# A change to a kernel

A Trainium2 kernel in raw Bass. Each change is traced through the code before it is run; then its result is given, and at the end why.

## The inputs

From the reference program:

~~~python
kernel_name = 'mk_gnn_ffn_d1_gnn_r8_4ae0c5'
~~~

The reference program's inputs, by name, type and shape:

~~~text
x: float32 [12500, 256]
src: int32 [200000]
dst: int32 [200000]
L0_gnn_W1: float32 [256, 512]
L0_gnn_b1: float32 [512]
L0_gnn_W2: float32 [512, 256]
L0_gnn_b2: float32 [256]
L0_gnn_gamma: float32 [256]
L0_gnn_beta: float32 [256]
L0_ffn_W_gat: float32 [256, 16]
L0_ffn_att_src: float32 [4, 4]
L0_ffn_att_dst: float32 [4, 4]
L0_ffn_b_gat: float32 [16]
L0_ffn_ln_gamma: float32 [16]
L0_ffn_ln_beta: float32 [16]
L0_ffn_W1: float32 [4, 256, 512]
L0_ffn_b1: float32 [4, 512]
L0_ffn_W2: float32 [4, 512, 256]
L0_ffn_b2: float32 [4, 256]
L0_ffn_edge_index: int32 [2, 131072]
~~~

## The kernel

This version passes the check below. Parts that the changes do not touch are left out, as marked.

~~~python
import numpy as np
import concourse.bass as bass
from concourse import mybir
from contextlib import ExitStack
F32 = mybir.dt.float32
BF16 = mybir.dt.bfloat16
I32 = mybir.dt.int32
U32 = mybir.dt.uint32
ALU = mybir.AluOpType
ACT = mybir.ActivationFunctionType
AX = mybir.AxisListType
P = 128
N = 12500
D = 256
NW = (N + P - 1) // P
NP = NW * P
LASTROWS = N - (NW - 1) * P
KC = D // P
E_GNN = 200000
# ... lines 20 to 23 left out
ROW = HG + 2 * HEADS
# ... lines 25 to 31 left out
def tiles_bound(edges):
    most = (edges + NW * (P - 1)) // P
    return (most + 7) // 8 * 8
# ... lines 35 to 66 left out
def past(k, least):
    return type(k) is not int or k >= least
def more(k, ahead, n):
    return type(k) is not int or k + ahead < n
class Signals:
    def __init__(self, nc):
        self.nc, self.taken = nc, []
    def enter_context(self, handle):
        self.taken.append(handle)
        return handle
# ... lines 77 to 80 left out
class Steps:
    def __init__(self, eng, sem):
        self.eng, self.sem, self.n = eng, sem, 0
# ... lines 84 to 86 left out
    def settle(self):
        self.eng.wait_ge(self.sem, self.n)
# ... lines 89 to 91 left out
def window_values(nc, row, start, count, engine):
    return nc.values_load_multi_w_load_instructions(
        row[0:1, bass.ds(start, count)], engines=[engine], min_val=0, max_val=NW - 1,
        skip_runtime_bounds_check_because="the table is clamped to the last window")[1]
def inverse_root(nc, dve, me, v, root, inv, s_ask, s_root, n):
    dve.sem_inc(s_ask)
# ... lines 98 to 106 left out
def make_consts(nc, ctx, sems):
    def sb(name, shape, dt):
        return ctx.enter_context(nc.sbuf_tensor(name, shape, dt))
# ... lines 110 to 114 left out
        "before": sb("before", [P, P], BF16), "notbefore": sb("notbefore", [P, P], BF16),
# ... lines 116 to 119 left out
    s_io = c["sems"].enter_context(nc.alloc_semaphore("c_iota"))
    s_set = c["sems"].enter_context(nc.alloc_semaphore("c_set"))
    s_sel = c["sems"].enter_context(nc.alloc_semaphore("c_sel"))
# ... lines 123 to 145 left out
        def _(dve):
            for name, v in (("ident", 0.0), ("ident_b", 0.0), ("before", 0.0), ("notbefore", 1.0),
                            ("upto", 0.0), ("ones", 1.0), ("ones_b", 1.0)):
                nc.vector.memset(c[name][:, :], v).then_inc(s_set, 1)
            nc.vector.memset(c["pick"][:, :, :], 0.0).then_inc(s_set, 1)
            nc.vector.memset(c["zeros_b"][:, :], 0.0)
            dve.wait_ge(s_io, 1)
            nc.vector.tensor_copy(c["iota_f"][:, :], c["iota_i"][:, :])
            nc.vector.tensor_copy(c["iota_b"][:, :], c["iota_i"][:, :])
    return c
class Placement:
    def __init__(self, nc, c, ps, tag, ctx, cols, listed, win_b, rec):
        self.nc, self.c, self.nb, self.listed, self.win_b, self.rec = nc, c, cols // B, listed, win_b, rec
        def sb(name, shape, dt):
            return ctx.enter_context(nc.sbuf_tensor(tag + name, shape, dt))
        def sem(name):
            return c["sems"].enter_context(nc.alloc_semaphore(tag + name))
        self.place = ps[:, 2, 0:B * NB_W].rearrange("p (j w) -> p j w", w=NB_W)
        self.hot = sb("hot_w", [P, 2, B, NB_W], BF16)
# ... lines 165 to 178 left out
    def vector(self, dve, k, i, s, first):
# ... lines 180 to 184 left out
        v.tensor_tensor(self.picked[:, :, :], self.place, self.hot[:, s, :, :], ALU.mult).then_inc(self.s_read, 1)
# ... lines 186 to 191 left out
        v.tensor_copy(self.ring[:, s, :, :], self.rec[:, bass.ds(k * B, B), :]).then_inc(self.s_pos, 1)
    def tensor(self, pe, k, s):
        mm, hot, c = self.nc.tensor.matmul, self.hot, self.c
        def add(to, n, lhs, j):
            return mm(self.place[:, to:to + n, :], lhs, hot[:, s, j:j + 1, :].to_broadcast([P, n, NB_W]) if n > 1
                      else hot[:, s, j:j + 1, :], start=False, stop=True, skip_group_check=True)
# ... lines 198 to 207 left out
    def gpsimd(self, pool, k, s):
        pool.wait_ge(self.s_pos, k + 1)
        pool.sem_inc(self.s_tick)
        for j in range(B):
            self.nc.gpsimd.indirect_dma_start(
                out=self.listed, out_offset=bass.IndirectOffsetOnAxis(ap=self.pos[:, s, j:j + 1], axis=0),
                in_=self.ring[:, s, j, :], in_offset=None,
                bounds_check=self.listed.shape[0] - 1, oob_is_err=False).then_inc(self.s_sc[s], 16)
# ... lines 216 to 227 left out
def window_row(nc, c, dve, pe, ps, ntb, after, s_row, s_rowd, s_win, win_row):
    chunk = 416
    row = ps[:, 3, :]
    assert ntb % chunk == 0
    if pe:
        pe.wait_ge(s_row, 1)
    for q in range(ntb // chunk):
        at = slice(q * chunk, (q + 1) * chunk)
        if pe:
            if q:
                pe.wait_ge(s_win, q)
            nc.tensor.matmul(row[:, 0:chunk], c["ones"][0:NW, :], after[0:NW, at], start=True, stop=True).then_inc(s_rowd, 1)
        else:
            dve.wait_ge(s_rowd, q + 1)
            nc.vector.tensor_scalar(win_row[0:1, at], row[0:1, 0:chunk], float(NW - 1), None, ALU.min).then_inc(s_win, 1)
SR = E_FFN // P
MERGED = E_FFN + P * P
SC = (E_FFN + N + P - 1) // P
# ... lines 246 to 251 left out
def count_degrees(nc, c, ps, dst, deg, windows_fall):
# ... lines 253 to 256 left out
    with ExitStack() as ctx:
        def sb(name, shape, dt):
            return ctx.enter_context(nc.sbuf_tensor("d_" + name, shape, dt))
        def sem(name):
            return c["sems"].enter_context(nc.alloc_semaphore("d_" + name))
        dst_i = sb("dst", [P, cols], I32)
        part = sb("part", [P, cols], I32)
        nxt = sb("next", [P, 1], I32)
        win = sb("win", [P, cols], BF16)
        lo = sb("lo", [P, cols], BF16)
# ... lines 267 to 271 left out
        hist, small = ps[:, 0, :], ps[:, 1, :]
        s_pad, s_ld, s_dve, s_hot, s_hist, s_sum, s_fall, s_falls = (
            sem(x) for x in ("pad", "ld", "dve", "hot", "hist", "sum", "fall", "falls"))
        with nc.Block() as block:
            @block.sync
            def _(sp):
                sp.wait_ge(s_pad, 1)
                load_edges(sp, dst_i, dst, E_GNN, s_ld)
                with nc.allow_non_contiguous_dma(reason="one edge of each partition"):
                    sp.dma_start(nxt[0:P - 1, :], bass.AP(tensor=dst.tensor, offset=cols0,
                                                          ap=[[cols0, P - 1], [1, 1]])).then_inc(s_ld, 16)
            @block.vector
            def _(dve):
# ... lines 285 to 288 left out
                dve.sem_inc(s_pad)
# ... lines 290 to 300 left out
                dve.sem_inc(s_fall)
# ... lines 302 to 315 left out
            def _(pe):
                pe.wait_ge(s_fall, 1)
                nc.tensor.matmul(small[:, 4:6], c["ones_b"][:, :], fall_b[:, :], start=True, stop=True).then_inc(s_falls, 1)
                nc.tensor.matmul(hist[:, 0:NW], c["zeros_b"][:, :], c["zeros_b"][:, 0:NW], start=True, stop=False)
                def both(k, i, s, first, last):
                    pe.wait_ge(s_hot, k + 1)
                    for j in range(CB):
                        m = nc.tensor.matmul(hist[:, 0:NW], hot_lo[:, s, j, :], hot_w[:, s, j, :], start=False,
                                             stop=last and j == CB - 1)
                    m.then_inc(s_hist, 1)
                pairs(pe, nb, both)
                pe.wait_ge(s_hist, nb)
                pe.sem_inc(s_sum)
# ... lines 329 to 331 left out
def sort_edges(nc, c, ps, src, dst, merged, idx, same, ends, dst_hi, dst_lo):
    head, head_row, dst0, whole = ends
    with ExitStack() as ctx:
        def sb(name, shape, dt=F32):
            return ctx.enter_context(nc.sbuf_tensor("q_" + name, shape, dt))
        def sem(name):
            return c["sems"].enter_context(nc.alloc_semaphore("q_" + name))
        dst_i = sb("dst", [P, SR], I32)
        src_i = sb("src", [P, SR], I32)
        X = sb("X", [P, 2, SR])
        loops = sb("loops", [P, SR])
        node_i = sb("node", [P, SR], I32)
# ... lines 344 to 352 left out
        part = sb("part", [P, SC], I32)
# ... lines 354 to 358 left out
        TU = ps[:, 4:6, :].rearrange("p b (c q) -> p (b c) q", q=P)
        UN = ps[:, 6, 0:P]
        s_io, s_ld, s_dve, s_turn, s_t, s_list, s_out, s_key, s_up = (
            sem(x) for x in ("io", "ld", "dve", "turn", "t", "list", "out", "key", "up"))
        blocks = SR // P
        turns = 2 * (ALL_BITS - FREE_BITS)
        with nc.Block() as block:
            @block.sync
            def _(sp):
                sp.dma_start(dst_i[:, :], dst.rearrange("(p n) -> p n", n=SR)).then_inc(s_ld, 16)
                sp.dma_start(src_i[:, :], src.rearrange("(p n) -> p n", n=SR)).then_inc(s_ld, 16)
                sp.wait_ge(s_list, 1)
                sp.dma_start(merged[0:E_FFN].rearrange("(p n) -> p n", n=SR), X[:, 0, :]).then_inc(s_out, 16)
                sp.dma_start(merged[E_FFN:MERGED].rearrange("(p n) -> p n", n=P), UT[:, 0, :]).then_inc(s_out, 16)
                sp.wait_ge(s_out, 32)
                sp.dma_start(key[:, :], merged[0:SC * P].bitcast(I32).rearrange("(p n) -> p n", n=SC)).then_inc(s_key, 16)
            @block.gpsimd
            def _(pool):
                nc.gpsimd.iota(node_i[:, :], [[-1, SR]], base=E_FFN - 1, channel_multiplier=-SR).then_inc(s_io, 1)
                nc.gpsimd.iota(own_i[:, :], [[0, 1]], base=0, channel_multiplier=1).then_inc(s_io, 1)
# ... lines 379 to 416 left out
            def _(dve):
# ... lines 418 to 474 left out
                for k in range(FREE_BITS + 1, ALL_BITS + 1):
                    b = k - 1 - FREE_BITS
                    me.link(v.tensor_scalar(X[:, 0, :], X[:, at, :], turn_sign[:, b:b + 1], None, ALU.mult))
                    dve.sem_inc(s_turn)
# ... lines 479 to 482 left out
                    dve.sem_inc(s_turn)
# ... lines 484 to 488 left out
                dve.sem_inc(s_turn)
# ... lines 490 to 492 left out
                dve.sem_inc(s_turn)
                dve.wait_ge(s_up, turns + 2)
                last = TU[:, :, P - 16:P - 8].rearrange("q c p -> q p c")
# ... lines 496 to 504 left out
                dve.sem_inc(s_turn)
# ... lines 506 to 508 left out
                dve.sem_inc(s_turn)
# ... lines 510 to 515 left out
                dve.sem_inc(s_list)
# ... lines 517 to 528 left out
def group_edges(nc, c, ps, deg, src, dst, pairs_list, src_rows, dst_rows):
# ... lines 530 to 532 left out
    with ExitStack() as ctx:
        def sb(name, shape, dt):
            return ctx.enter_context(nc.sbuf_tensor("r_" + name, shape, dt))
        def sem(name):
            return c["sems"].enter_context(nc.alloc_semaphore("r_" + name))
# ... lines 538 to 550 left out
        s_pad, s_ld, s_tail, s_dve, s_cnt, s_base, s_listed, s_back, s_split, s_rows = (
            sem(x) for x in ("pad", "ld", "tail", "dve", "cnt", "base", "listed", "back", "split", "rows"))
        with nc.Block() as block:
            @block.sync
            def _(sp):
                sp.wait_ge(s_pad, 1)
                load_edges(sp, dst_i, dst, edges, s_ld)
                sp.dma_start(pairs_list[edges:cols0 * P, :].rearrange("(a n) c -> a (n c)", a=1),
                             tail[:, 0:cols0 * P - edges, :].rearrange("a n c -> a (n c)")).then_inc(s_tail, 16)
                sp.wait_ge(s_listed, 1)
                sp.dma_start(back[:, :, :], pairs_list.rearrange("(p n) c -> p n c", p=P)).then_inc(s_back, 16)
                sp.wait_ge(s_split, 1)
                sp.dma_start(src_rows.rearrange("r n -> (r n)").rearrange("(p n) -> p n", p=P), split[:, 0, :]).then_inc(s_rows, 16)
                sp.dma_start(dst_rows.rearrange("r n -> (r n)").rearrange("(p n) -> p n", p=P), split[:, 1, :]).then_inc(s_rows, 16)
                sp.wait_ge(s_rows, 32)
            @block.scalar
            def _(act):
                act.wait_ge(s_pad, 1)
                load_edges(act, src_i, src, edges, s_ld)
            @block.gpsimd
            def _(pool):
                pool.wait_ge(s_tail, 16)
                pairs(pool, cols // B, lambda k, i, s, first, last: pl.gpsimd(pool, k, s))
                pl.settle(pool)
                pool.sem_inc(s_listed)
            @block.vector
            def _(dve):
# ... lines 578 to 584 left out
                dve.sem_inc(s_pad)
# ... lines 586 to 595 left out
                dve.sem_inc(s_base)
                pairs(dve, cols // B, lambda k, i, s, first, last: pl.vector(dve, k, i, s, first))
# ... lines 598 to 600 left out
            def _(pe):
                nc.tensor.matmul(ps[:, 0, 0:NW], c["ones"][:, :], deg[:, :], start=True, stop=True).then_inc(s_cnt, 1)
                pe.wait_ge(s_base, 1)
                pl.start(base_r)
                pairs(pe, cols // B, lambda k, i, s, first, last: pl.tensor(pe, k, s))
def copy_rows(nc, c, src, dst, src_rows, dst_rows):
    edges = E_GNN
    flat = columns_of(edges) * P
    with nc.sbuf_tensor("w_tail", [1, 2, P], I32) as tail:
        s_tail = c["sems"].enter_context(nc.alloc_semaphore("w_tail"))
        s_rows = c["sems"].enter_context(nc.alloc_semaphore("w_rows"))
        with nc.Block() as block:
            @block.vector
            def _(dve):
                nc.vector.memset(tail[:, 0, :], 0).then_inc(s_tail, 1)
                nc.vector.memset(tail[:, 1, :], 2 * NW * P).then_inc(s_tail, 1)
            @block.sync
            def _(sp):
                sp.wait_ge(s_tail, 2)
                for n, (a, rows) in enumerate(((src, src_rows), (dst, dst_rows))):
                    to = rows.rearrange("r n -> (r n)")
                    sp.dma_start(to[0:edges].rearrange("(a n) -> a n", a=16),
# ... lines 623 to 629 stand in the diff
        def sb(name, shape, dt=F32):
            return ctx.enter_context(nc.sbuf_tensor("t_" + name, shape, dt))
        def sem(name):
            return c["sems"].enter_context(nc.alloc_semaphore("t_" + name))
        count_r = sb("count_r", [P, NW])
        some = sb("some", [P, NW])
        ends_e = sb("ends_e", [P, NW])
        whole = sb("whole", [P, NW], I32)
        first_r = sb("first_r", [P, NW])
# ... lines 639 to 644 left out
        own_i = sb("own_i", [P, blocks], I32)
        own = sb("own", [P, blocks])
        wide = sb("wide", [P, blocks, NW])
        wide2 = sb("wide2", [P, blocks, NW])
        win_c = sb("win_c", [P, blocks])
        node_c = sb("node_c", [P, blocks])
        row_c = sb("row_c", [P, blocks])
        row_i = sb("row_i", [P, blocks], U32)
        step_i = sb("step_i", [P, ntb], I32)
        step_f = sb("step_f", [P, ntb])
        after = sb("after", [P, ntb])
        got = sb("got", [P, 2, blocks, P], I32)
        back_f = sb("back_f", [P, 2, 2, P])
        turned = ps[:, 4:6, 0:2 * P].rearrange("p s (f q) -> p s f q", q=P)
# ... lines 659 to 665 stand in the diff
                nc.gpsimd.iota(own_i[:, :], [[P, blocks]], base=0, channel_multiplier=1).then_inc(s_iota, 1)
                pool.wait_ge(s_rowi, 1)
                for b in range(blocks):
                    for n, rows in enumerate((src_rows, dst_rows)):
                        nc.gpsimd.indirect_dma_start(
                            out=got[:, n, b, :], out_offset=None, in_=rows,
                            in_offset=bass.IndirectOffsetOnAxis(ap=row_i[:, b:b + 1], axis=0),
                            bounds_check=columns_of(E_GNN) - 1, oob_is_err=False).then_inc(s_got, 16)
            @block.vector
            def _(dve):
                me = Steps(dve, s_dve)
                v = nc.vector
                def by_step(x):
                    return x[:, None, :].to_broadcast([P, blocks, NW])
                def by_window(x):
                    return x[:, :, None].to_broadcast([P, blocks, NW])
# ... lines 682 to 687 left out
                for x, y in ((first_r, 0.0), (last_r, -1.0)):
                    me.link(v.tensor_scalar(whole[:, :], (first_r if x is first_r else ends_e)[:, :], y, 0.0, ALU.add, ALU.max))
# ... lines 690 to 696 left out
                dve.sem_inc(s_ends)
# ... lines 698 to 707 left out
                dve.sem_inc(s_rowi)
# ... lines 709 to 712 left out
                v.tensor_scalar(after[0:NW, :], step_f[0:NW, :], ends[0:NW, 0:1], None, ALU.is_ge).then_inc(s_row, 1)
                window_row(nc, c, dve, None, ps, ntb, after, s_row, s_rowd, s_win, win_row)
                dve.wait_ge(s_got, 32 * blocks)
                for b in range(blocks):
# ... lines 717 to 723 left out
                    v.tensor_copy(lo_f[:, b * P:(b + 1) * P], turned[:, b % 2, 1, :]).then_inc(s_out, 1)
            @block.tensor
            def _(pe):
                nc.tensor.matmul(ps[:, 0, 0:NW], c["ones"][:, :], deg[:, :], start=True, stop=True).then_inc(s_cnt, 1)
                pe.wait_ge(s_ends, 1)
                nc.tensor.matmul(small[0:NW, 1:2], ends_r[0:1, :], c["ones"][0:1, 0:1], start=True, stop=True).then_inc(s_endc, 1)
                window_row(nc, c, None, pe, ps, ntb, after, s_row, s_rowd, s_win, win_row)
                for b in range(blocks):
                    pe.wait_ge(s_bf, b + 1)
                    if b >= 2:
                        pe.wait_ge(s_out, b - 1)
                    for f in range(2):
                        m = nc.tensor.transpose(turned[:, b % 2, f, :], back_f[:, b % 2, f, :], c["ident"][:, :])
                    m.then_inc(s_tr, 1)
# ... lines 738 to 763 left out
def square_rows(nc, act, Z, junk, rstd, s_sub, s_each, s_sq):
    def rows(k, i, s, first, last):
        if not first:
            act.wait_ge(s_each, k - 1)
        nc.scalar.activation(junk[:, s, :], Z[:, bass.ds(k, 1), :].rearrange("p a d -> p (a d)"), ACT.Square,
                             accum_out=rstd[:, bass.ds(k, 1)]).then_inc(s_each, 1)
    window_pairs(act, s_sub, rows)
    act.wait_ge(s_each, NW)
    act.sem_inc(s_sq)
def node_rows(dram, w0, n):
    return dram[w0 * P:(w0 + n) * P, :].rearrange("(w p) d -> p w d", p=P)
def first_norm(nc, c, x, Z, deg, dinv, table):
    with ExitStack() as ctx:
        def sem(name):
            return c["sems"].enter_context(nc.alloc_semaphore("n1_" + name))
# ... lines 779 to 781 left out
        inv = ctx.enter_context(nc.sbuf_tensor("n1_inv", [P, NW], F32))
        junk = ctx.enter_context(nc.sbuf_tensor("n1_junk", [P, 2, D], F32))
        s_ask, s_root = sem("ask"), sem("root")
        s_pad, s_dve, s_sub, s_each, s_sq, s_z, s_t = (
            sem(n) for n in ("pad", "dve", "sub", "each", "sq", "z", "t"))
        s_x = [sem(f"x{g}") for g in range(GROUPS)]
        with nc.Block() as block:
            @block.sync
            def _(sp):
                for g in range(GROUPS):
                    n = GW if g < GROUPS - 1 else GW - 1
                    sp.dma_start(Z[:, g * GW:g * GW + n, :], node_rows(x, g * GW, n)).then_inc(s_x[g], 16)
                sp.wait_ge(s_pad, 1)
                sp.dma_start(Z[0:LASTROWS, NW - 1, :], x[(NW - 1) * P:N, :]).then_inc(s_x[GROUPS - 1], 16)
                for g in range(GROUPS):
                    sp.wait_ge(s_z, g + 1)
                    sp.dma_start(node_rows(table, g * GW, GW), group(Z, g)).then_inc(s_t, 16)
                sp.wait_ge(s_t, 16 * GROUPS)
            @block.vector
            def _(dve):
                me = Steps(dve, s_dve)
                nc.vector.memset(Z[:, NW - 1, :], 0.0).then_inc(s_pad, 1)
                me.link(nc.vector.tensor_scalar(dinv[:, :], deg[:, :], 1.0, None, ALU.add))
# ... lines 805 to 809 left out
                row_scales(nc, dve, me, rstd, s_sq, (root[:, :], inv[:, :], s_ask, s_root, 2))
                me.link(nc.vector.tensor_tensor(rstd[:, :], rstd[:, :], dinv[:, :], ALU.mult))
                for g in range(GROUPS):
                    scale_rows(nc, Z, rstd, s_z, g)
            @block.scalar
            def _(act):
                take_root(nc, act, dinv[:, :], root[:, :], s_ask, s_root, 1)
                square_rows(nc, act, Z, junk, rstd, s_sub, s_each, s_sq)
                take_root(nc, act, rstd[:, :], root[:, :], s_ask, s_root, 2)
QT = 4
# ... lines 820 to 835 stand in the diff
    with ExitStack() as ctx:
        def sem(name):
            return c["sems"].enter_context(nc.alloc_semaphore(tag + name))
# ... lines 839 to 844 stand in the diff
            dst_hi, dst_lo, counts = count
            hist = ps[:, 6, 0:NW]
            hot_hi = ctx.enter_context(nc.sbuf_tensor(tag + "hot_hi", [P, 2, CT, NW], BF16))
            hot_lo = ctx.enter_context(nc.sbuf_tensor(tag + "hot_lo", [P, 2, CT, P], BF16))
            s_pair, s_counted = sem("pair"), sem("counted")
            counts_of = COUNTED // CT
# ... lines 851 to 878 stand in the diff
                rounds(pool, n, gather)
            @block.vector
            def _(dve):
                def one_hot(k, s, wait):
                    if wait:
                        dve.wait_ge(s_mm, k - 3)
                    nc.vector.tensor_tensor(hot[:, s % 4, :, :], steps[:, None, :].to_broadcast([P, QT, P]),
                                            lo_f[:, bass.ds(k * QT, QT), None].to_broadcast([P, QT, P]),
                                            ALU.is_equal).then_inc(s_hot, 1)
                wins = []
                def mark(k, i, s, first):
                    pair = i * HALF_SLOTS + s // 2
                    at = bass.ds(pair * CT, CT)
                    if s % 2 == 0:
                        if not first or s // 2 >= 2:
                            dve.wait_ge(s_counted, pair - 1)
                        nc.vector.tensor_tensor(hot_hi[:, s // 2 % 2, :, :], steps[:, None, 0:NW].to_broadcast([P, CT, NW]),
                                                dst_hi[:, at, None].to_broadcast([P, CT, NW]), ALU.is_equal)
# ... lines 897 to 903 stand in the diff
                        one_hot(k + 2, s + 2, past(k, 2))
                    if s % 2 == 0:
                        wins[:] = window_values(nc, win_row, k * QT, 2 * QT, mybir.EngineType.DVE)
                    dve.wait_ge(s_mm, k + 1)
                    for j in range(QT):
                        if past(k, 1) or j:
                            dve.wait_ge(s_add, k * QT + j)
                        z = Z[:, bass.ds(wins[s % 2 * QT + j], 1), :]
                        nc.vector.tensor_tensor(z, z, part[:, s % 2, j:j + 1, :],
# ... lines 913 to 916 left out
                rounds(dve, n, add)
                if count:
                    dve.wait_ge(s_counted, n * HALF_SLOTS)
                    nc.vector.tensor_copy(counts[:, :], hist)
            @block.tensor
            def _(pe):
                if count:
                    nc.tensor.matmul(hist, c["zeros_b"][:, :], c["zeros_b"][:, 0:NW], start=True, stop=False)
                def sum_marks(i, s, last):
                    pe.wait_ge(s_pair, i * HALF_SLOTS + s // 2 + 1)
                    for j in range(CT):
# ... lines 928 to 940 stand in the diff
                        sum_marks(i, s, last)
                rounds(pe, n, product)
def between(nc, c, ps, W1, b1, W2, Z, dinv, table):
    T = 2
    steps = NW // T
    with ExitStack() as ctx:
        def sb(name, shape):
            return ctx.enter_context(nc.sbuf_tensor("m_" + name, shape, F32))
        def sem(name):
            return c["sems"].enter_context(nc.alloc_semaphore("m_" + name))
# ... lines 951 to 965 left out
        with nc.Block() as block:
            @block.sync
            def _(sp):
                sp.dma_start(w1[:, :, :], W1.rearrange("(k p) f -> p k f", p=P)).then_inc(s_w, 16)
                sp.dma_start(w2[:, :, :], W2.rearrange("(k p) f -> p k f", p=P)).then_inc(s_w, 16)
                with nc.allow_non_contiguous_dma(reason="one bias vector onto partitions"):
                    sp.dma_start(b1c[:, :], b1.rearrange("(k p) -> p k", p=P)).then_inc(s_b, 16)
                def store(k, i, s, first, last):
                    sp.wait_ge(s_h, k + 1)
                    sp.dma_start(table[bass.ds(k * (T * P), T * P), :].rearrange("(t p) d -> p t d", p=P),
                                 Z[:, bass.ds(k * T, T), :]).then_inc(s_st[s], 16)
                pairs(sp, steps, store)
                for s in range(2):
                    sp.wait_ge(s_st[s], 16 * ((steps + 1 - s) // 2))
            @block.tensor
            def _(pe):
# ... lines 982 to 1002 left out
                def turn(k, s, first):
# ... lines 1004 to 1010 left out
                def product(k, i, s, first, last):
                    if not last:
                        turn(k + 1, 1 - s, first and s == 0)
                    pe.wait_ge(s_zt, k + 1)
                    if not first:
                        pe.wait_ge(s_add, k - 1)
                    for t in range(T):
                        for q in range(KC):
                            m = nc.tensor.matmul(hp[:, s, t, :], zt[:, s, q, t, :], w12[:, q, :],
                                                 start=(q == 0), stop=(q == KC - 1))
                    m.then_inc(s_hp, 1)
# ... lines 1022 to 1024 left out
            def _(act):
                def copy(k, i, s, first, last):
                    act.wait_ge(s_tp, k + 1)
                    if not first:
                        act.wait_ge(s_hp, k - 1)
                    nc.scalar.copy(zt[:, s, :, :, :], tp[:, s, :, :, :]).then_inc(s_zt, 1)
                pairs(act, steps, copy)
            @block.vector
            def _(dve):
# ... lines 1034 to 1044 left out
                def scale(k, s, first):
                    if not first:
                        dve.wait_ge(s_tp, k - 1)
                    nc.vector.tensor_tensor(zs[:, s, :, :], Z[:, bass.ds(k * T, T), :],
                                            dinv[:, bass.ds(k * T, T), None].to_broadcast([P, T, D]), ALU.mult).then_inc(s_zs, 1)
# ... lines 1050 to 1062 left out
def batch_norm(nc, c, ps, x, b2, gamma, beta, wgat, att_src, att_dst, Z, dinv, x2, xn, table):
    T = 2
    groups = GROUPS
    with ExitStack() as ctx:
        def sb(name, shape):
            return ctx.enter_context(nc.sbuf_tensor("b_" + name, shape, F32))
        def sem(name):
            return c["sems"].enter_context(nc.alloc_semaphore("b_" + name))
# ... lines 1071 to 1095 left out
        with nc.Block() as block:
            @block.sync
            def _(sp):
# ... lines 1099 to 1120 left out
                sp.dma_start(node_rows(table, 0, NW), heads[:, :, :]).then_inc(s_stt, 16)
# ... lines 1122 to 1126 left out
            def _(dve):
# ... lines 1128 to 1161 left out
                def put(k, s, first):
                    if not first:
                        dve.wait_ge(s_tp, k - 1)
                    nc.vector.tensor_copy(stage[:, s, :, :], Z[:, bass.ds(k * T, T), :]).then_inc(s_stage, 1)
                def keep(k, i, s, first, last):
# ... lines 1167 to 1169 left out
                    nc.vector.tensor_copy(heads[:, bass.ds(k * T, T), 0:HG], hp[:, s, :, :]).then_inc(s_h, 1)
# ... lines 1171 to 1178 left out
                dve.sem_inc(s_tab)
# ... lines 1180 to 1197 left out
            def _(pe):
# ... lines 1199 to 1204 left out
                def squares(k, i, s, first, last):
                    pe.wait_ge(s_sq, k + 1)
                    n = LASTROWS if last else P
                    nc.tensor.matmul(total[:, 1, 0:D], c["ones"][0:n, :], sq[0:n, s, :],
                                     start=first and s == 0, stop=last).then_inc(s_hsq, 1)
                pairs(pe, NW, squares)
                pe.wait_ge(s_hsq, NW)
                pe.sem_inc(s_cs2)
                def turn(k, s, first):
# ... lines 1214 to 1220 left out
                def product(k, i, s, first, last):
                    if not last:
                        turn(k + 1, 1 - s, first and s == 0)
                    pe.wait_ge(s_zt, k + 1)
                    if not first:
                        pe.wait_ge(s_h, k - 1)
                    for t in range(T):
                        for q in range(KC):
                            m = nc.tensor.matmul(hp[:, s, t, :], zt[:, s, q, t, :], wg[:, q, :], start=(q == 0), stop=(q == KC - 1))
                    m.then_inc(s_hp, 1)
                turn(0, 0, True)
                pairs(pe, NW // T, product)
CW = 102
CHUNKS = SC // CW
DEEP = 3
# ... lines 1236 to 1239 left out
def attend(nc, c, ps, table, idx, same, ends, hist, places, place, xn, W1, b1, W2, b2, made):
# ... lines 1241 to 1244 left out
    with ExitStack() as ctx:
        def sb(name, shape, dt=F32):
            return ctx.enter_context(nc.sbuf_tensor("a_" + name, shape, dt))
        def sem(name):
            return c["sems"].enter_context(nc.alloc_semaphore("a_" + name))
        got = sb("got", [P, DEEP, CW, ROW])
# ... lines 1251 to 1286 left out
        s_dve, s_first, s_use, s_gap, s_exp, s_row, s_kept, s_pos, s_cnt, s_tail, s_turned = (
            sem(x) for x in ("dve", "first", "use", "gap", "exp", "row", "kept", "pos", "cnt", "tail", "turned"))
# ... lines 1289 to 1291 left out
        s_got = [sem(f"got{k}") for k in range(CHUNKS)]
# ... lines 1293 to 1296 left out
        with nc.Block() as block:
            @block.gpsimd
            def _(pool):
                nc.gpsimd.iota(node_i[:, :], [[P, NW]], base=0, channel_multiplier=1).then_inc(s_io, 1)
                nc.gpsimd.indirect_dma_start(
                    out=first_dst[:, :], out_offset=None, in_=table,
                    in_offset=bass.IndirectOffsetOnAxis(ap=dst0[:, 0:1], axis=0)).then_inc(s_first, 16)
                for k in range(CHUNKS):
                    if k >= DEEP:
                        pool.wait_ge(s_use, k - DEEP + 1)
                    for j in range(CW):
                        at = k * CW + j
                        nc.gpsimd.indirect_dma_start(
                            out=got[:, k % DEEP, j, :], out_offset=None, in_=table,
                            in_offset=bass.IndirectOffsetOnAxis(ap=idx[:, at:at + 1], axis=0)).then_inc(s_got[k], 16)
                pool.wait_ge(s_kept, 1)
                nc.gpsimd.indirect_dma_start(
                    out=heads_in[:, :], out_offset=None, in_=places,
                    in_offset=bass.IndirectOffsetOnAxis(ap=head_row[:, 0:1], axis=0)).then_inc(s_head, 16)
# ... lines 1316 to 1341 left out
            def _(act):
                def store(k):
                    act.wait_ge(s_row, k + 1)
# ... lines 1345 to 1371 left out
                act.sem_inc(s_kept)
# ... lines 1373 to 1377 left out
            def _(pe):
                nc.tensor.matmul(counted[:, 0:NW], c["upto"][:, :], hist[:, :], start=True, stop=True)
                nc.tensor.matmul(counted[:, NW:2 * NW], c["ones"][:, :], hist[:, :], start=True, stop=True).then_inc(s_cnt, 1)
                def turn(k, i, s, begin):
# ... lines 1382 to 1388 left out
                def product(k, i, s, first, last):
# ... lines 1390 to 1431 left out
            def _(dve):
# ... lines 1433 to 1440 left out
                def part(k):
                    return slice(k * CW, (k + 1) * CW)
                def take_own(k):
                    dve.wait_ge(s_got[k], 16 * CW)
# ... lines 1445 to 1461 left out
                def take_gaps(k):
# ... lines 1463 to 1466 left out
                    dve.sem_inc(s_gap)
                def weigh(k):
# ... lines 1469 to 1475 left out
                    dve.sem_inc(s_use)
                def sum_up(k, lo, hi):
# ... lines 1478 to 1484 left out
                    if hi == CH:
                        dve.sem_inc(s_row)
# ... lines 1487 to 1547 left out
                dve.sem_inc(s_tail)
# ... lines 1549 to 1554 left out
                dve.sem_inc(s_link)
# ... lines 1556 to 1558 left out
                dve.sem_inc(s_chain)
# ... lines 1560 to 1565 left out
                dve.sem_inc(s_pair)
# ... lines 1567 to 1571 left out
                dve.sem_inc(s_fix)
HELD = 16
def combine(nc, c, places, place, b_gat, ln_gamma, ln_beta, x2, made, out):
# ... lines 1575 to 1577 left out
    with ExitStack() as ctx:
        def sb(name, shape, dt=F32):
            return ctx.enter_context(nc.sbuf_tensor("g_" + name, shape, dt))
        def sem(name):
            return c["sems"].enter_context(nc.alloc_semaphore("g_" + name))
# ... lines 1583 to 1601 left out
        with nc.Block() as block:
            @block.gpsimd
            def _(pool):
                for n, (lo, hi) in enumerate(parts):
                    for w in range(lo, hi):
                        nc.gpsimd.indirect_dma_start(
                            out=tiled[:, w, :], out_offset=None, in_=places,
                            in_offset=bass.IndirectOffsetOnAxis(ap=place[:, w:w + 1], axis=0)).then_inc(s_tiled[n], 16)
            @block.sync
            def _(sp):
                for n, v in enumerate((b_gat, ln_gamma, ln_beta)):
                    sp.dma_start(vecs[:, n, :], v.rearrange("(a h) -> a h", a=1).to_broadcast([P, HG])).then_inc(s_w, 16)
                for k in range(pairs_of):
                    s = k % HELD
                    if k >= HELD:
                        sp.wait_ge(s_out[s], 16 * (k // HELD))
                    sp.dma_start(y[:, s, :, :, :].rearrange("p t e d -> p t (e d)"),
                                 made[k * XT * P:(k + 1) * XT * P, :].rearrange("(t p) d -> p t d", p=P)).then_inc(s_in[s], 16)
                    sp.dma_start(res[:, s, :, :], node_rows(x2, k * XT, XT)).then_inc(s_in[s], 16)
            @block.scalar
            def _(act):
# ... lines 1623 to 1631 left out
                for n, (lo, hi) in enumerate(parts):
                    act.wait_ge(s_ask, n + 1)
                    nc.scalar.activation(root_all[:, 0:hi - lo], two_all[:, 0:hi - lo], ACT.Sqrt).then_inc(s_root, 1)
                    act.wait_ge(s_e, n + 1)
                    nc.scalar.activation(gates[:, lo:hi, :], gap_all[:, 0:hi - lo, :], ACT.Exp).then_inc(s_x, 1)
# ... lines 1637 to 1643 left out
            def _(dve):
                me = Steps(dve, s_dve)
                v = nc.vector
                def gates_of(n, lo, hi):
# ... lines 1648 to 1686 left out
                    dve.sem_inc(s_e)
# ... lines 1688 to 1693 left out
                def mix(k):
# ... lines 1695 to 1705 left out
                    dve.sem_inc(s_done)
                k = 0
                for n, (lo, hi) in enumerate(parts):
                    gates_of(n, lo, hi)
                    while (k + 1) * XT <= hi:
                        mix(k)
                        k += 1
def gnn_ffn(nc, x, src, dst, gW1, gb1, gW2, gb2, ggamma, gbeta, wgat, att_src, att_dst, b_gat, ln_gamma, ln_beta,
            fW1, fb1, fW2, fb2, edge_index, out):
    def dram(name, shape, dt=F32):
        return nc.dram_tensor(name, shape, dt, kind="Internal").ap()
    gnn_slots = blocks_bound(E_GNN)
    gnn_list = dram("gnn_list", [columns_of(E_GNN) * P, 2], I32)
# ... lines 1719 to 1724 stand in the diff
    xn = dram("xn", [NP, D])
    rows3 = dram("rows3", [NP, ROW])
    places = dram("places", [SC * P, ROW])
    made = dram("made", [NP, NE * D])
    with ExitStack() as ctx:
        def sb(name, shape, dt=F32):
            return ctx.enter_context(nc.sbuf_tensor(name, shape, dt))
        c = make_consts(nc, ctx, Signals(nc))
        ps = ctx.enter_context(nc.psum_tensor("ps", [P, 8, BANK], F32))
# ... lines 1734 to 1736 left out
        hist = sb("hist", [P, NW])
        with ExitStack() as gctx:
            def gsb(name, shape, dt=F32):
                return gctx.enter_context(nc.sbuf_tensor(name, shape, dt))
            gnn_idx = gsb("gnn_idx", [P, gnn_slots], U32)
            gnn_lo = gsb("gnn_lo", [P, gnn_slots])
            gnn_win = gsb("gnn_win", [1, gnn_slots], I32)
            dst_hi = gsb("dst_hi", [P, COUNTED], BF16)
            dst_lo = gsb("dst_lo", [P, COUNTED], BF16)
            deg = gsb("deg", [P, NW])
            dinv = gsb("dinv", [P, NW])
            falls = gsb("windows_fall", [1, 1], I32)
            copy_rows(nc, c, src, dst, src_rows, dst_rows)
            c["sems"].give_back()
            sort_edges(nc, c, ps, edge_index[0], edge_index[1], merged, ffn_idx, same, ends, dst_hi, dst_lo)
            c["sems"].give_back()
            count_degrees(nc, c, ps, dst, deg, falls)
            c["sems"].give_back()
            fall = nc.values_load(falls[0:1, 0:1], min_val=0, max_val=2 * P)
# ... lines 1756 to 1771 stand in the diff
        place = sb("place", [P, NW], U32)
        attend(nc, c, ps, rows3, ffn_idx, same, ends, hist, places, place, xn, fW1, fb1, fW2, fb2, made)
        c["sems"].give_back()
        combine(nc, c, places, place, b_gat, ln_gamma, ln_beta, x2, made, out)
_INS = ["x", "src", "dst", "L0_gnn_W1", "L0_gnn_b1", "L0_gnn_W2", "L0_gnn_b2", "L0_gnn_gamma", "L0_gnn_beta",
        "L0_ffn_W_gat", "L0_ffn_att_src", "L0_ffn_att_dst", "L0_ffn_b_gat", "L0_ffn_ln_gamma", "L0_ffn_ln_beta",
        "L0_ffn_W1", "L0_ffn_b1", "L0_ffn_W2", "L0_ffn_b2", "L0_ffn_edge_index"]
def kernel(**inputs):
    import concourse.bacc as bacc
# ... lines 1781 to 1791 left out
~~~

## The check

Each version is built for the chip and then run in the instruction-level simulator with its race detector on. The run must end, and the outputs must be finite and agree with the reference within bounds. A version can fail by a data race, a semaphore race, a deadlock, NaN or inf, wrong values, a read of memory that it has not written, or a refusal by the build. The simulator fills memory that was never written with NaN and refuses most reads of bytes that still belong to an earlier tile.

## Change 1, to the kernel above

~~~diff
--- before.py
+++ after.py
@@ -623,7 +623,7 @@
                                  a[0:edges].rearrange("(a n) -> a n", a=16)).then_inc(s_rows, 16)
                     sp.dma_start(to[edges:flat].rearrange("(a n) -> a n", a=1), tail[:, n, 0:flat - edges]).then_inc(s_rows, 16)
                 sp.wait_ge(s_rows, 64)
-def take_tiles(nc, c, ps, deg, src_rows, dst_rows, idx, lo_f, win_row):
+def take_tiles(nc, c, ps, deg, src_rows, dst_rows, idx, lo_f, win_row, sources):
     ntb = blocks_bound(E_GNN)
     blocks = ntb // P
     with ExitStack() as ctx:
@@ -659,7 +659,13 @@
         small = ps[:, 1, :]
         s_dve, s_iota, s_cnt, s_ends, s_endc, s_row, s_rowd, s_win, s_rowi, s_got, s_bf, s_tr, s_out = (
             sem(x) for x in ("dve", "iota", "cnt", "ends", "endc", "row", "rowd", "win", "rowi", "got", "bf", "tr", "out"))
+        s_src = sem("src")
         with nc.Block() as block:
+            @block.sync
+            def _(sp):
+                sp.wait_ge(s_got, 32 * blocks)
+                sp.dma_start(sources.rearrange("(b q) n -> q b n", q=P // BY_ROWS), got[BY_ROWS - 1:P:BY_ROWS, 0, :, :]).then_inc(s_src, 16)
+                sp.wait_ge(s_src, 16)
             @block.gpsimd
             def _(pool):
                 nc.gpsimd.iota(step_i[:, :], [[1, ntb]], base=0, channel_multiplier=0).then_inc(s_iota, 1)
@@ -820,16 +826,19 @@
 SLOTS = 8
 HALF_SLOTS = SLOTS // 2
 def rounds(eng, n, body):
-    for s in range(SLOTS):
-        body(s, 0, s, True, False)
-    with eng.Fori(1, n - 1) as i:
-        for s in range(SLOTS):
-            body(i * SLOTS + s, i, s, False, False)
-    for s in range(SLOTS):
-        body((n - 1) * SLOTS + s, n - 1, s, False, s == SLOTS - 1)
+    assert n % 2 == 0 and n > 4
+    for k in range(2 * SLOTS):
+        body(k, k // SLOTS, k % SLOTS, k < SLOTS, False, k // SLOTS)
+    with eng.Fori(1, n // 2 - 1) as i:
+        for k in range(2 * SLOTS):
+            body(i * (2 * SLOTS) + k, i * 2 + k // SLOTS, k % SLOTS, False, False, k // SLOTS)
+    for k in range((n - 2) * SLOTS, n * SLOTS):
+        body(k, k // SLOTS, k % SLOTS, False, k == n * SLOTS - 1, k // SLOTS % 2)
+BY_ROWS = SLOTS * QT
+ROWS_SP = P // 2
 CT = 5
 COUNTED = (SR + CT * SLOTS // 2 - 1) // (CT * SLOTS // 2) * (CT * SLOTS // 2)
-def convolve(nc, c, ps, tag, table, Z, idx, lo_f, win_row, count=None):
+def convolve(nc, c, ps, tag, table, Z, idx, lo_f, win_row, sources, count=None):
     quads = tiles_bound(E_GNN) // QT
     n = quads // SLOTS
     assert quads % SLOTS == 0
@@ -839,6 +848,8 @@
         ring = ctx.enter_context(nc.sbuf_tensor(tag + "ring", [P, SLOTS, QT], U32))
         got = ctx.enter_context(nc.sbuf_tensor(tag + "got", [P, SLOTS, QT, D], F32))
         hot = ctx.enter_context(nc.sbuf_tensor(tag + "hot", [P, 4, QT, P], F32))
+        singly = ctx.enter_context(nc.sbuf_tensor(tag + "singly", [P, 2, D], F32))
+        listed = ctx.enter_context(nc.sbuf_tensor(tag + "listed", [1, 2, P], I32))
         part = ps[:, 0:4, :].rearrange("p (s b) (j d) -> p s (b j) d", s=2, d=D)
         steps = ps[:, 7, 0:P]
         if count:
@@ -851,28 +862,61 @@
             assert n * HALF_SLOTS == counts_of
         s_step, s_idx, s_hot, s_mm, s_add, s_tick = (sem(n) for n in ("step", "idx", "hot", "mm", "add", "tick"))
         s_got = [sem(f"got{s}") for s in range(SLOTS)]
+        s_list, s_took = sem("list"), sem("took")
+        s_row_sp = [sem(f"row_sp{h}") for h in range(2)]
+        s_row_act = [sem(f"row_act{h}") for h in range(2)]
         HALF = SLOTS // 2
+        def fetch_rows(eng, engine, h, lo, hi, s_row):
+            for p0 in range(lo, hi, 8):
+                nodes = nc.values_load_multi_w_load_instructions(
+                    listed[0:1, h, p0:p0 + 8], engines=[engine], min_val=0, max_val=NP - 1,
+                    skip_runtime_bounds_check_because="a source is a node, and the list's last row is filled with node 0")[1]
+                for p, node in enumerate(nodes):
+                    eng.dma_start(singly[p0 + p:p0 + p + 1, h, :], table[bass.ds(node, 1), :]).then_inc(s_row, 16)
         with nc.Block() as block:
+            @block.sync
+            def _(sp):
+                for h in range(2):
+                    sp.dma_start(listed[:, h, :], sources[h:h + 1, :]).then_inc(s_list, 16)
+                def fetch(k, i, s, first, last, h):
+                    if s:
+                        return
+                    sp.wait_ge(s_list, i * 16 + 16)
+                    if past(i, 2):
+                        sp.wait_ge(s_mm, i * SLOTS - SLOTS)
+                    fetch_rows(sp, mybir.EngineType.SP, h, 0, ROWS_SP, s_row_sp[h])
+                    if more(i, 2, n):
+                        sp.wait_ge(s_took, i + 1)
+                        sp.dma_start(listed[:, h, :], sources[bass.ds(i + 2, 1), :]).then_inc(s_list, 16)
+                rounds(sp, n, fetch)
             @block.scalar
             def _(act):
                 nc.scalar.copy(steps, c["iota_f"][:, :]).then_inc(s_step, 1)
-                def indices(k, i, s, first, last):
+                def indices(k, i, s, first, last, h):
                     if s % HALF == 0:
                         if not first:
                             act.wait_ge(s_mm, k - SLOTS + HALF)
                         nc.scalar.copy(ring[:, s:s + HALF, :].rearrange("p s j -> p (s j)"),
                                        idx[:, bass.ds(k * QT, HALF * QT)]).then_inc(s_idx, 1)
+                        if s == 0:
+                            act.wait_ge(s_list, i * 16 + 16)
+                            if past(i, 2):
+                                act.wait_ge(s_mm, i * SLOTS - SLOTS)
+                        middle = (ROWS_SP + P) // 2
+                        fetch_rows(act, mybir.EngineType.Activation, h, middle if s else ROWS_SP, P if s else middle, s_row_act[h])
+                        if s:
+                            act.sem_inc(s_took)
                 rounds(act, n, indices)
             @block.gpsimd
             def _(pool):
-                def gather(k, i, s, first, last):
+                def gather(k, i, s, first, last, h):
                     if s % HALF == 0:
                         pool.wait_ge(s_idx, i * 2 + s // HALF + 1)
                         pool.sem_inc(s_tick)
                     if not first:
                         pool.wait_ge(s_mm, k - SLOTS + 1)
                         pool.sem_inc(s_tick)
-                    for j in range(QT):
+                    for j in range(QT if s < SLOTS - 1 else QT - 1):
                         nc.gpsimd.indirect_dma_start(
                             out=got[:, s, j, :], out_offset=None, in_=table,
                             in_offset=bass.IndirectOffsetOnAxis(ap=ring[:, s, j:j + 1], axis=0)).then_inc(s_got[s], 16)
@@ -897,7 +941,7 @@
                     else:
                         nc.vector.tensor_tensor(hot_lo[:, s // 2 % 2, :, :], steps[:, None, :].to_broadcast([P, CT, P]),
                                                 dst_lo[:, at, None].to_broadcast([P, CT, P]), ALU.is_equal).then_inc(s_pair, 1)
-                def add(k, i, s, first, last):
+                def add(k, i, s, first, last, h):
                     if count:
                         mark(k, i, s, first)
                     if more(k, 2, quads):
@@ -928,13 +972,19 @@
                         m = nc.tensor.matmul(hist, hot_lo[:, s // 2 % 2, j, :], hot_hi[:, s // 2 % 2, j, :], start=False,
                                              stop=last and j == CT - 1)
                     m.then_inc(s_counted, 1)
-                def product(k, i, s, first, last):
+                def product(k, i, s, first, last, h):
                     pe.wait_ge(s_hot, k + 1)
-                    pe.wait_ge(s_got[s], i * (16 * QT) + 16 * QT)
+                    each = 16 * (QT if s < SLOTS - 1 else QT - 1)
+                    pe.wait_ge(s_got[s], i * each + each)
+                    if s == SLOTS - 1:
+                        turn = i // 2 if type(i) is int else (i - h) // 2
+                        pe.wait_ge(s_row_sp[h], turn * (16 * ROWS_SP) + 16 * ROWS_SP)
+                        pe.wait_ge(s_row_act[h], turn * (16 * (P - ROWS_SP)) + 16 * (P - ROWS_SP))
                     if past(k, 2):
                         pe.wait_ge(s_add, k * QT - QT)
                     for j in range(QT):
-                        m = nc.tensor.matmul(part[:, s % 2, j, :], hot[:, s % 4, j, :], got[:, s, j, :],
+                        m = nc.tensor.matmul(part[:, s % 2, j, :], hot[:, s % 4, j, :],
+                                             singly[:, h, :] if s == SLOTS - 1 and j == QT - 1 else got[:, s, j, :],
                                              start=True, stop=True)
                     m.then_inc(s_mm, 1)
                     if count and s % 2:
@@ -1719,6 +1769,7 @@
     src_rows = dram("src_rows", [columns_of(E_GNN), P], I32)
     dst_rows = dram("dst_rows", [columns_of(E_GNN), P], I32)
     merged = dram("merged", [MERGED])
+    sources = dram("sources", [tiles_bound(E_GNN) // BY_ROWS, P], I32)
     rows1 = dram("rows1", [NP, D])
     rows2 = dram("rows2", [NP, D])
     x2 = dram("x2", [NP, D])
@@ -1756,16 +1807,16 @@
             with nc.If(fall != 0):
                 group_edges(nc, c, ps, deg, src, dst, gnn_list, src_rows, dst_rows)
                 c["sems"].give_back()
-            take_tiles(nc, c, ps, deg, src_rows, dst_rows, gnn_idx, gnn_lo, gnn_win)
+            take_tiles(nc, c, ps, deg, src_rows, dst_rows, gnn_idx, gnn_lo, gnn_win, sources)
             c["sems"].give_back()
             with nc.sbuf_tensor("Z", [P, NW, D], F32) as Z:
                 first_norm(nc, c, x, Z, deg, dinv, rows1)
                 c["sems"].give_back()
-                convolve(nc, c, ps, "u_", rows1, Z, gnn_idx, gnn_lo, gnn_win)
+                convolve(nc, c, ps, "u_", rows1, Z, gnn_idx, gnn_lo, gnn_win, sources)
                 c["sems"].give_back()
                 between(nc, c, ps, gW1, gb1, gW2, Z, dinv, rows2)
                 c["sems"].give_back()
-                convolve(nc, c, ps, "v_", rows2, Z, gnn_idx, gnn_lo, gnn_win, (dst_hi, dst_lo, hist))
+                convolve(nc, c, ps, "v_", rows2, Z, gnn_idx, gnn_lo, gnn_win, sources, (dst_hi, dst_lo, hist))
                 c["sems"].give_back()
                 batch_norm(nc, c, ps, x, gb2, ggamma, gbeta, wgat, att_src, att_dst, Z, dinv, x2, xn, rows3)
                 c["sems"].give_back()
~~~

### Trace

1. Hunks in order.
 - `take_tiles` gains `sources` and semaphore `s_src`. A sync block stores `got[31:128:32, 0, :, :]` to DRAM.
 - `rounds` unrolls two rounds per trip and passes a parity `h`. `BY_ROWS` = 32 and `ROWS_SP` = 64 are new.
 - `convolve` gains `singly` [P,2,D], `listed` [1,2,P], and semaphores `s_list`, `s_took`, `s_row_sp[2]`, `s_row_act[2]`.
 - A sync block loads lists and issues single-row DMAs. The scalar block issues the other rows.
 - `gather` skips j = 3 of slot 7. `add` only takes `h`. `product` has new waits and reads `singly`.
 - `gnn_ffn` adds DRAM `sources` and passes it on.

2. Constants. NW = 98. `tiles_bound` = (200000 + 98·127)//128 = 1659, rounded up to 1664. So quads = 416 and n = 52, and `sources` has 1664/32 = 52 rows. The assertion `n % 2 == 0 and n > 4` holds. `blocks_bound` is left out; its result must be a multiple of 416, and 1664 gives blocks = 13.

3. Does the store pick the right tiles? Partition 31+32q of block b is tile 128b+32q+31 = 32(4b+q)+31. Row 4b+q of `sources` is `"(b q) n -> q b n"` with q = 4. With b = 13, both sides are [4,13,128]. Round i handles tiles 32i to 32i+31, and its last one is slot 7, j = 3, tile 32i+31. They match. Partitions are stepped only in dim 0. The wait for 32·13 = 416 covers all 26 gathers, and `sp.wait_ge(s_src, 16)` completes the store before the block ends.

4. The loop. Prologue: k = 0..15, i = 0,1. `Fori(1, 25)` gives trips 1..24, k = 16..399. The tail gives 400..415. At trip 1, k = 16 has i = 2, h = 0; k = 24 has i = 3, h = 1. In the tail, k//8 = 50, 51 gives h = 0, 1. `first` is true for k < 8 only, as before, so `mark` and `gather` keep their guards. The run is complete.

5. Is `turn` right? For i = 3, h = 1: (3−1)//2 = 1, wait 1·1024+1024 = 2048, the second use of parity 1. For i = 51 it is 25, wait 26·1024 = 26624. That equals all the increments on `s_row_sp[1]`: 26 rounds of 64 DMAs by 16. Whether the expression type lowers `//` is not shown; no fault is counted on it.

6. Are the row DMAs protected from each other and from PE? The fetch of round i waits `s_mm >= 8i−8`. For i = 2 that is 8, meaning k = 7 of round 0 has finished. That product waited for the full 1024 on both parity-0 semaphores. Thus no parity-0 increment is pending when the next 64 rows start, and the old reader of `singly[:, 0, :]` has finished. Rounds i and i+1 use different semaphores. SP writes partitions 0..63; ACT writes 64..95 at s = 0 and 96..127 at s = 4. These are disjoint and cover all 128. `singly` is fully written before its matmul reads it.

7. Slot 7 gathers: 3·16 = 48 per round. `each` = 48, wait i·48+48. The unwritten `got[:, 7, 3, :]` is replaced by `singly` in the matmul, so it is never read. Its shape [P, D] matches the other rhs slices.

8. Deadlock? PE at k = 7 needs ACT rows issued at s = 4 of round 0, which have no s_mm wait. At round 1, ACT s = 0 waits `s_mm >= 4`, and s = 4 waits 8. The first needs k = 3, the second k = 7, whose rows were issued in round 0. SP in round 0 waits `s_took >= 1`, incremented by ACT after its s = 4 loads; ACT needs only the first list. SP then starts round 1 needing only lists. No cycle appears.

9. Overwrite of `listed[:, h, :]`. SP has loaded its own values, and `s_took >= i+1` says ACT has loaded its share of list i. Only ACT increments `s_took`, once a round. In the last rounds `more(i, 2, n)` is false for i = 50, 51, so no row beyond 51 is read. ACT cannot finish round i+1 before round i, so the count has one meaning.

10. What does `s_list` count? Before the loop SP issues, with nothing between:
 `for h in range(2): sp.dma_start(listed[:, h, :], sources[h:h+1, :]).then_inc(s_list, 16)`.
 That leaves 32 increments in flight on one semaphore. Round 0 then does `sp.wait_ge(s_list, i * 16 + 16)`, which is 16, and ACT does the same. Is value 16 tied to list 0? Only if the first DMA's increments all land first.

11. The Trainium skill, on DMA, says completion is not FIFO per issuing engine. It also says that with two DMAs in flight on one semaphore, a wait for the first's total can be met by the second's increments. Both list DMAs are on SP's queue, and that does not make the first DMA's increments all land first. So 16 can be made partly by list 1 while `listed[0, 0, :]` has not landed. The next instruction loads node numbers from `listed[0:1, 0, 0:8]`.

12. Does the steady state close it? At the end of round 0, SP issues list 2 on `s_list`. Round 1 waits 32 while lists 0, 1, 2 may supply 48, so list 2 can stand in for list 1. At round 2 the wait is 48, and list 3, issued at the end of round 1, is also outstanding. No wait requires list i+1 complete before list i+2 is issued: `s_took` covers list i only. The ambiguity is present in every round except the last, where all 832 are required.

13. Contrast within this kernel: slot semaphores `s_got[s]`, `s_st[s]`, `s_row_sp[h]`, and waits for the full total as in `sp.wait_ge(s_out, 32)`. `s_list` is the one new semaphore with partial waits and overlapping DMAs.

14. Remaining places. `singly` adds 2048 bytes and `listed` 1024 bytes per partition; a full total cannot be formed. The SP and ACT row DMAs copy fp32 to fp32, HBM to SBUF, with no cast, legal on HWDGE. `table` and `sources` are finished in earlier blocks. Node values come from `src_rows`, whose tail is set to 0, so they lie in 0..NP−1.

15. Weighing. The indices, row counts, `singly` reuse and deadlock checks close. The shared `s_list` does not: the first wait, for 16 with 32 in flight, is open already in round 0 of the first `convolve`. It depends on no data, so a race detector should report it there, as a wait that different increments can meet. The associated unordered read of `listed` is its consequence. What could save the version is a simulator that treats DMAs of one queue as completing in order. The forecast is a semaphore race on `s_list`.

Verdict before the run: it fails with a semaphore race (chance of passing: 22 in 100).

### Result

The version failed with a semaphore race.

~~~text
SemaphoreRace: SP (I-2378) waits for semaphore $114 u_list >= 16, which can be met by SP (I-2367) (incremented it to 16) and also by SP (I-2368) (incremented it to 32): on hardware the wait may pass after either.
~~~

## Trying a fix

Steps 10 to 12 found this: SP (I-2367) and SP (I-2368) are the two list loads taking `u_list` to 16 and 32, and SP (I-2378) is round 0's wait for 16. Each `listed` half needs its own semaphore and count, for later rounds and ACT too.

~~~diff
--- before.py
+++ after.py
@@ -863,5 +863,5 @@
         s_step, s_idx, s_hot, s_mm, s_add, s_tick = (sem(n) for n in ("step", "idx", "hot", "mm", "add", "tick"))
         s_got = [sem(f"got{s}") for s in range(SLOTS)]
-        s_list, s_took = sem("list"), sem("took")
+        s_list, s_took = [sem(f"list{h}") for h in range(2)], sem("took")
         s_row_sp = [sem(f"row_sp{h}") for h in range(2)]
         s_row_act = [sem(f"row_act{h}") for h in range(2)]
@@ -878,9 +878,9 @@
             def _(sp):
                 for h in range(2):
-                    sp.dma_start(listed[:, h, :], sources[h:h + 1, :]).then_inc(s_list, 16)
+                    sp.dma_start(listed[:, h, :], sources[h:h + 1, :]).then_inc(s_list[h], 16)
                 def fetch(k, i, s, first, last, h):
                     if s:
                         return
-                    sp.wait_ge(s_list, i * 16 + 16)
+                    sp.wait_ge(s_list[h], i * 8 + (16 - 8 * h))
                     if past(i, 2):
                         sp.wait_ge(s_mm, i * SLOTS - SLOTS)
@@ -888,5 +888,5 @@
                     if more(i, 2, n):
                         sp.wait_ge(s_took, i + 1)
-                        sp.dma_start(listed[:, h, :], sources[bass.ds(i + 2, 1), :]).then_inc(s_list, 16)
+                        sp.dma_start(listed[:, h, :], sources[bass.ds(i + 2, 1), :]).then_inc(s_list[h], 16)
                 rounds(sp, n, fetch)
             @block.scalar
@@ -900,5 +900,5 @@
                                        idx[:, bass.ds(k * QT, HALF * QT)]).then_inc(s_idx, 1)
                         if s == 0:
-                            act.wait_ge(s_list, i * 16 + 16)
+                            act.wait_ge(s_list[h], i * 8 + (16 - 8 * h))
                             if past(i, 2):
                                 act.wait_ge(s_mm, i * SLOTS - SLOTS)
~~~

Rounds 0 and 1 wait for 16, rounds 2 and 3 for 32, and rounds 50 and 51 for 416, each on its own parity. List i + 2 is issued only after SP's wait for list i and, through `s_took`, after ACT's. So one list load at a time is in flight per semaphore. The patch adds one semaphore per `convolve`. The remaining risk is a fault in the later rounds, which the first stop kept from running. Chance of passing: 80 in 100.

The patched version passed the check.

The pass bears the cause out: both list loads stay in flight, each on its own semaphore, and the waits count each parity's loads. The patch cures the fault and gives up no overlap and no part of the change. The run does not test the initial loads, the reload and the two waits apart from one another, and the patched version was not run on a chip. No other printed place shows the slip.

## Why change 1 failed

The deciding rule is in the Trainium skill's DMA page: completion is not FIFO per issuing engine, and with two DMAs in flight on one semaphore, a wait for the first's total can be met by the second's increments; the page's advice is one semaphore per in-flight slot. Before the change there was no list to load: slot 7's fourth tile came by the gather into `got`, counted on `s_got[s]`, one semaphore per slot.

A chip could be harmed too: node numbers would be loaded from `listed` before list 0 lands, with the runtime bounds check skipped. That corruption is not run.

The trace in hindsight. The verdict before the run was right. Steps 10 and 11 decided it, and step 12 extends it soundly to every later round but the last, whose wait of 52·16 = 832 needs every increment. Step 5 left the lowering of `//` open; `turn` still uses it in the patched version, which was built and passed. Step 14 takes the zero tail from `copy_rows`; when `group_edges` runs, the list contents rest on left-out lines. Step 15 left open whether the simulator orders DMAs of one queue for this check; the message shows that it does not. The pass supports steps 3, 4 and 6 to 9 in the simulator, and no second fault showed.

To carry over. When several DMAs count on one semaphore, compare each wait value with all increments that can be in flight on it. An increment that the wait does not count is safe only when it is ordered after the wait or after the increments that the wait counts. Where it is ordered after neither, add such an order, or give each buffer its own semaphore and its own use count.
